# A change to a kernel

A Trainium2 kernel in Tile for eight cores. Each change is traced through the code before it is run; then its result is given, and at the end why.

## The kernel

This version passes the check below.

~~~python
from concourse import bass, mybir
F32 = mybir.dt.float32
BF16 = mybir.dt.bfloat16
I32 = mybir.dt.int32
ACT = mybir.ActivationFunctionType
ALU = mybir.AluOpType
B = 4
N = 100
D = 320
H = 20
J = 361
JP = 366
CTX = 192
EPS = 1e-5
CH = ((0, 128), (128, 96), (224, 96))
HEAD0 = (0, 8, 14)
NPAIR = (4, 3, 3)
PP = (((0, 0), (0, 1)), ((0, 2), (0, 3)), ((1, 0), (1, 1)), ((1, 2), (2, 0)), ((2, 1), (2, 2)))
JT = (121, 120, 120)
def input_shard_spec():
    b8 = ("core_a", "core_b", "hbm")
    return {"x": (b8, None, None), "ctx_768": (b8, None, None)}
def kernel(tc, ins, outs):
    nc = tc.nc
    out = outs[0]
    P = "L0_xattn_"
    from contextlib import ExitStack
    with ExitStack() as es:
        const = es.enter_context(tc.sbuf_pool(name="const", bufs=1))
        work = es.enter_context(tc.sbuf_pool(name="work", bufs=2))
        ps_s = es.enter_context(tc.psum_pool(name="ps_s", bufs=2))
        ps_o = es.enter_context(tc.psum_pool(name="ps_o", bufs=2))
        ps_m = es.enter_context(tc.psum_pool(name="ps_m", bufs=2))
        x0 = const.tile([N, B, D], BF16, name="x0")
        xv = ins["x"][:, :, :].rearrange("b n d -> n b d")
        vec = const.tile([32, D], BF16, name="vec")
        w = {}
        def load_w(key, bias=None):
            t = const.tile([128, 3, D], BF16, name="w_" + key)
            src = ins[P + key]
            nc.sync.dma_start(out=t[:, 0, :], in_=src[0:128, :])
            nc.sync.dma_start(out=t[0:96, 1:3, :], in_=src[128:320, :].rearrange("(c p) n -> p c n", p=96))
            if bias is not None:
                nc.gpsimd.dma_start(out=t[96:97, 2, :], in_=ins[P + bias][None, :])
            w[key] = t
        nc.sync.dma_start(out=x0[:, 0:2, :], in_=xv[:, 0:2, :])
        for i, k in enumerate(("n1_g", "n1_b", "n2_g", "n2_b", "n3_g", "n3_b")):
            nc.gpsimd.dma_start(out=vec[i:i + 1, :], in_=ins[P + k][None, :])
        load_w("q1")
        load_w("k1")
        load_w("v1")
        nc.sync.dma_start(out=x0[:, 2:4, :], in_=xv[:, 2:4, :])
        ctx = const.tile([128, B, 3, CTX], BF16, name="ctx")
        nc.vector.memset(ctx[96:128, :, :, :], 0.0)
        nc.sync.dma_start(
            out=ctx[0:120, :, :, :].rearrange("p b t c -> p b (t c)"),
            in_=ins["ctx_768"][:, 0:360, :].rearrange("b (p t) c -> p b (t c)", t=3))
        nc.sync.dma_start(out=ctx[120:121, :, 0, :],
                          in_=ins["ctx_768"][:, 360:361, :].rearrange("b o c -> o b c"))
        wk2 = const.tile([96, 2, D], BF16, name="wk2")
        wv2 = const.tile([96, 2, D], BF16, name="wv2")
        nc.sync.dma_start(out=wk2[:], in_=ins[P + "k2"][:, :].rearrange("(c p) n -> p c n", p=96))
        nc.sync.dma_start(out=wv2[:], in_=ins[P + "v2"][:, :].rearrange("(c p) n -> p c n", p=96))
        load_w("o1_w", "o1_b")
        load_w("q2")
        load_w("o2_w", "o2_b")
        w1 = const.tile([128, 3, 2560], BF16, name="w1")
        nc.sync.dma_start(out=w1[:, 0, :], in_=ins[P + "ff_w1"][0:128, :])
        nc.sync.dma_start(out=w1[0:96, 1:3, :],
                          in_=ins[P + "ff_w1"][128:320, :].rearrange("(c p) n -> p c n", p=96))
        nc.gpsimd.dma_start(out=w1[96:97, 2, :], in_=ins[P + "ff_b1"][None, :])
        w2 = const.tile([128, 10, D], BF16, name="w2")
        nc.sync.dma_start(out=w2[:], in_=ins[P + "ff_w2"][:, :].rearrange("(c p) n -> p c n", p=128))
        b2 = const.tile([N, D], BF16, name="b2")
        nc.gpsimd.dma_start(out=b2[:], in_=ins[P + "ff_b2"][None, :].broadcast_to([N, D]))
        ident = const.tile([128, 128], BF16, name="ident")
        nc.vector.memset(ident[:], 0.0)
        nc.gpsimd.affine_select(out=ident[:], in_=ident[:], compare_op=ALU.not_equal, fill=1.0,
                                base=0, pattern=[[-1, 128]], channel_multiplier=1)
        pidx = const.tile([128, 1], I32, name="pidx")
        nc.gpsimd.iota(pidx[:], pattern=[[0, 1]], base=0, channel_multiplier=1)
        par_i = const.tile([128, 1], I32, name="par_i")
        nc.vector.tensor_scalar(par_i[:], pidx[:], 4, 1, op0=ALU.logical_shift_right, op1=ALU.bitwise_and)
        mask = const.tile([128, 2], F32, name="mask")
        nc.vector.tensor_copy(mask[:, 1:2], par_i[:])
        nc.vector.tensor_scalar(mask[:, 0:1], mask[:, 1:2], -1.0, 1.0, op0=ALU.mult, op1=ALU.add)
        mhalf = const.tile([N, 2], F32, name="mhalf")
        nc.vector.memset(mhalf[:], -0.5)
        v1 = [const.tile([128, H, 17], BF16, name=f"v1_{b}") for b in range(B)]
        v2 = [const.tile([128, 3, H, 17], BF16, name=f"v2_{b}") for b in range(B)]
        for b in range(B):
            nc.gpsimd.memset(v1[b][:, :, 16:17], 1.0)
            nc.gpsimd.memset(v2[b][:, :, :, 16:17], 1.0)
        pt = [const.tile([128, 2, 432], BF16, name=f"pt{i}") for i in range(4)]
        for t in pt:
            nc.gpsimd.memset(t[:, :, 400:432], 0.0)
        pt_n = [0]
        gb = const.tile([128, 3, 6], F32, name="gb")
        pv = ps_m.tile([128, 3, 32], BF16, tag="m", name="pv")
        for m, (c0, cn) in enumerate(CH):
            nc.tensor.transpose(pv[0:cn, m, 0:6], vec[0:6, c0:c0 + cn], ident[0:6, 0:6])
        nc.vector.tensor_copy(gb[:, 0, :], pv[:, 0, 0:6])
        nc.vector.tensor_copy(gb[0:96, 1:3, :], pv[0:96, 1:3, 0:6])
        ctxT = const.tile([96, 2, B, JP], BF16, name="ctxT")
        k2T = const.tile([128, 3, B, JP], BF16, name="k2T")
        def ctx_prep(b):
            for c in range(2):
                p = ps_m.tile([128, 512], BF16, tag="m", name="pctx")
                for t in range(3):
                    nc.tensor.transpose(p[0:96, t * 122:(t + 1) * 122],
                                        ctx[0:122, b, t, c * 96:(c + 1) * 96], ident[0:122, 0:122])
                nc.vector.tensor_copy(ctxT[:, c, b, :], p[0:96, 0:JP])
            for m, (c0, cn) in enumerate(CH):
                p = ps_m.tile([128, 512], F32, tag="m", name="pk2")
                for c in range(2):
                    nc.tensor.matmul(p[0:cn, 0:JP], wk2[:, c, c0:c0 + cn], ctxT[:, c, b, :],
                                     start=c == 0, stop=c == 1)
                nc.vector.tensor_copy(k2T[0:cn, m, b, :], p[0:cn, 0:JP])
            for t in range(3):
                p = ps_m.tile([128, 512], F32, tag="m", name="pv2")
                for c in range(2):
                    nc.tensor.matmul(p[0:122, 0:D], ctxT[:, c, b, t * 122:(t + 1) * 122], wv2[:, c, :],
                                     start=c == 0, stop=c == 1)
                nc.scalar.copy(v2[b][0:121, t, :, 0:16],
                               p[0:121, 0:D].rearrange("p (h d) -> p h d", h=H))
        def ln_T(xs, hT, li, ones):
            mv = work.tile([N, 2, 2], F32, name="mv")
            for i in range(2):
                st = work.tile([N, 6], F32, name="st")
                nc.vector.bn_stats(st[:], xs[i])
                nc.vector.bn_aggr(mv[:, i, :], st[:])
            ve = work.tile([N, 2], F32, name="ve")
            nc.vector.tensor_scalar(ve[:], mv[:, :, 1], EPS, None, op0=ALU.add)
            rs = work.tile([N, 2], F32, name="rs")
            nc.gpsimd.tensor_tensor(rs[:], ve[:], mhalf[:], op=ALU.pow)
            p = ps_m.tile([128, 3, 256], BF16, tag="m", name="pln")
            for i in range(2):
                z = work.tile([N, D], BF16, name="z")
                nc.vector.tensor_scalar(z[:], xs[i], mv[:, i, 0:1], rs[:, i:i + 1],
                                        op0=ALU.subtract, op1=ALU.mult)
                for m, (c0, cn) in enumerate(CH):
                    nc.tensor.transpose(p[0:cn, m, i * N:(i + 1) * N], z[:, c0:c0 + cn], ident[0:N, 0:N])
            for m, (c0, cn) in enumerate(CH):
                nc.vector.tensor_scalar(hT[0:cn, m, :], p[0:cn, m, 0:200],
                                        gb[0:cn, m, 2 * li:2 * li + 1], gb[0:cn, m, 2 * li + 1:2 * li + 2],
                                        op0=ALU.mult, op1=ALU.add)
        def q_proj(wq, hT, qp):
            for m, (c0, cn) in enumerate(CH):
                p = ps_m.tile([128, 512], F32, tag="m", name="pq")
                for k, (_, kn) in enumerate(CH):
                    nc.tensor.matmul(p[0:cn, 0:200], wq[0:kn, k, c0:c0 + cn], hT[0:kn, k, :],
                                     start=k == 0, stop=k == 2)
                for par in range(2):
                    nc.vector.tensor_scalar(qp[0:cn, m, :, par, :],
                                            p[0:cn, 0:200].rearrange("p (b n) -> p b n", b=2),
                                            mask[0:cn, par:par + 1], None, op0=ALU.mult)
        def scores(units, kT, nj, qp, vsel, po):
            started = set()
            for pairs, blocks in units:
                s = ps_s.tile([128, 2, 512], F32, tag="s", name="s")
                for t, (m, g) in enumerate(pairs):
                    for i, (b, j0, jn, _) in enumerate(blocks):
                        nc.tensor.matmul(s[0:nj, t, i * 200:(i + 1) * 200],
                                         kT(m, b, g, j0), qp[32 * g:32 * g + 32, m, b, :, :].rearrange("p a n -> p (a n)"),
                                         start=True, stop=True, tile_position=(32 * g, 0))
                pe = pt[pt_n[0] % len(pt)]
                pt_n[0] += 1
                nc.scalar.activation(pe[0:nj, :, 0:400], s[0:nj, :, 0:400], ACT.Exp, scale=0.25)
                for i, (b, j0, jn, vt) in enumerate(blocks):
                    for t, (m, g) in enumerate(pairs):
                        for par in range(2):
                            h = HEAD0[m] + 2 * g + par
                            o = i * 200 + par * 100
                            nc.tensor.matmul(po[b][:, h * 17:h * 17 + 17], pe[0:jn, t, o:o + 128], vt[0:jn, h, :],
                                             start=b not in started, stop=True, skip_group_check=True)
                            started.add(b)
        def attn_out(po, wo, aT, res, xout):
            p = ps_m.tile([128, 3, 256], BF16, tag="m", name="pat")
            for i in range(2):
                ov = po[i][0:N, 0:340].rearrange("p (h e) -> p h e", e=17)
                r = work.tile([N, H], F32, name="r")
                nc.vector.reciprocal(r[:], ov[:, :, 16])
                a = work.tile([N, H, 16], BF16, name="a")
                nc.vector.tensor_tensor(a[:], ov[:, :, 0:16], r[:].unsqueeze(2).broadcast_to([N, H, 16]), op=ALU.mult)
                af = a[:].rearrange("p h e -> p (h e)")
                for m, (c0, cn) in enumerate(CH):
                    nc.tensor.transpose(p[0:cn, m, i * N:(i + 1) * N], af[:, c0:c0 + cn], ident[0:N, 0:N])
            nc.vector.tensor_copy(aT[:, 0, :], p[:, 0, 0:200])
            nc.vector.tensor_copy(aT[0:96, 1:3, :], p[0:96, 1:3, 0:200])
            for i in range(2):
                q = ps_m.tile([128, 512], F32, tag="m", name="po_")
                for k, kn in enumerate((128, 96, 97)):
                    nc.tensor.matmul(q[0:N, 0:D], aT[0:kn, k, i * N:(i + 1) * N], wo[0:kn, k, :],
                                     start=k == 0, stop=k == 2)
                nc.vector.tensor_tensor(xout[:, i, :], q[0:N, 0:D], res[i], op=ALU.add)
        every = const.tile([N, 8, B, D], BF16, name="every")
        mine = const.tile([N, B, D], BF16, name="mine")
        G = range(2)
        h1T = [const.tile([128, 3, 200], BF16, name=f"h1T{g}") for g in G]
        h2T = [const.tile([128, 3, 200], BF16, name=f"h2T{g}") for g in G]
        h3T = [const.tile([128, 3, 200], BF16, name=f"h3T{g}") for g in G]
        a1T = [const.tile([128, 3, 200], BF16, name=f"a1T{g}") for g in G]
        a2T = [const.tile([128, 3, 200], BF16, name=f"a2T{g}") for g in G]
        for g in G:
            for t in (h3T[g], a1T[g], a2T[g]):
                nc.gpsimd.memset(t[96:97, 2, :], 1.0)
        k1T = [const.tile([128, 3, 200], BF16, name=f"k1T{g}") for g in G]
        q1p = [const.tile([128, 3, 2, 2, N], BF16, name=f"q1p{g}") for g in G]
        q2p = [const.tile([128, 3, 2, 2, N], BF16, name=f"q2p{g}") for g in G]
        x1 = [const.tile([N, 2, D], F32, name=f"x1_{g}") for g in G]
        x2 = [const.tile([N, 2, D], F32, name=f"x2_{g}") for g in G]
        x3 = [const.tile([N, 2, D], F32, name=f"x3_{g}") for g in G]
        ffT = [const.tile([128, 10, 200], BF16, name=f"ffT{g}") for g in G]
        def self_attn(g):
            ln_T([x0[:, 2 * g, :], x0[:, 2 * g + 1, :]], h1T[g], 0, False)
            q_proj(w["q1"], h1T[g], q1p[g])
            for m, (c0, cn) in enumerate(CH):
                p = ps_m.tile([128, 512], F32, tag="m", name="pk")
                for k, (_, kn) in enumerate(CH):
                    nc.tensor.matmul(p[0:cn, 0:200], w["k1"][0:kn, k, c0:c0 + cn], h1T[g][0:kn, k, :],
                                     start=k == 0, stop=k == 2)
                nc.vector.tensor_copy(k1T[g][0:cn, m, :], p[0:cn, 0:200])
            for i in range(2):
                p = ps_m.tile([128, 512], F32, tag="m", name="pv1")
                for k, (_, kn) in enumerate(CH):
                    nc.tensor.matmul(p[0:N, 0:D], h1T[g][0:kn, k, i * N:(i + 1) * N], w["v1"][0:kn, k, :],
                                     start=k == 0, stop=k == 2)
                nc.scalar.copy(v1[2 * g + i][0:N, :, 0:16], p[0:N, 0:D].rearrange("p (h d) -> p h d", h=H))
            po = [ps_o.tile([128, 512], F32, tag="o", name=f"o{i}") for i in range(2)]
            units = [(pp, [(i, 0, N, v1[2 * g + i]) for i in range(2)]) for pp in PP]
            scores(units, lambda m, b, rg, j0: k1T[g][32 * rg:32 * rg + 32, m, b * N:(b + 1) * N], N, q1p[g], None, po)
            attn_out(po, w["o1_w"], a1T[g], [x0[:, 2 * g + i, :] for i in range(2)], x1[g])
        def cross_q(g):
            ln_T([x1[g][:, i, :] for i in range(2)], h2T[g], 1, False)
            q_proj(w["q2"], h2T[g], q2p[g])
        def cross_attn(g):
            po = [ps_o.tile([128, 512], F32, tag="o", name=f"o{i}") for i in range(2)]
            units = []
            for kk in range(3):
                blocks = []
                for idx in (2 * kk, 2 * kk + 1):
                    b, t = divmod(idx, 3)
                    blocks.append((b, t * 122, JT[t], v2[2 * g + b][:, t]))
                for pp in PP:
                    units.append((pp, blocks))
            scores(units, lambda m, b, rg, j0: k2T[32 * rg:32 * rg + 32, m, 2 * g + b, j0:j0 + 121],
                   121, q2p[g], None, po)
            attn_out(po, w["o2_w"], a2T[g], [x1[g][:, i, :] for i in range(2)], x2[g])
        def ffn(g):
            ln_T([x2[g][:, i, :] for i in range(2)], h3T[g], 2, True)
            for i in range(2):
                nc.gpsimd.tensor_tensor(x3[g][:, i, :], x2[g][:, i, :], b2[:], op=ALU.add)
            for mt in range(5):
                p = ps_s.tile([128, 2, 512], F32, tag="s", name="pff")
                for ag in (1, 0):
                    for u in range(2):
                        c0 = ag * 1280 + (2 * mt + u) * 128
                        for k, kn in enumerate((128, 96, 97)):
                            nc.tensor.matmul(p[:, ag, u * 200:(u + 1) * 200], w1[0:kn, k, c0:c0 + 128], h3T[g][0:kn, k, :],
                                             start=k == 0, stop=k == 2)
                ge = work.tile([128, 400], BF16, name="ge")
                nc.scalar.activation(ge[:], p[:, 1, 0:400], ACT.Gelu)
                nc.vector.tensor_tensor(ffT[g][:, 2 * mt:2 * mt + 2, :].rearrange("p u n -> p (u n)"), p[:, 0, 0:400], ge[:], op=ALU.mult)
            for i in range(2):
                p = ps_m.tile([128, 512], F32, tag="m", name="py")
                for k in range(10):
                    nc.tensor.matmul(p[0:N, 0:D], ffT[g][:, k, i * N:(i + 1) * N], w2[:, k, :],
                                     start=k == 0, stop=k == 9)
                nc.vector.tensor_tensor(mine[:, 2 * g + i, :], p[0:N, 0:D], x3[g][:, i, :], op=ALU.add)
        self_attn(0)
        self_attn(1)
        cross_q(0)
        for b in range(B):
            ctx_prep(b)
        cross_attn(0)
        cross_q(1)
        cross_attn(1)
        ffn(0)
        ffn(1)
        with tc.collective(replica_groups=[list(range(8))], shared_outs=[every[:]], sems=1) as cc:
            (recv,) = cc.sems
            inc = cc.remote_dma_broadcast_einops(
                every[:].rearrange("p r b d -> p r (b d)"), mine[:].rearrange("p b d -> p (b d)"),
                remote_sem=recv, repeat="R p f -> S p R f")
            cc.wait_inc(recv, inc, acquire=[every[:]])
        for r in range(8):
            eng = nc.sync if r % 2 == 0 else nc.scalar
            eng.dma_start(out=out[4 * r:4 * r + 4, :, :].rearrange("b n d -> n b d"), in_=every[:, r])
~~~

## The check

Each version is built for the chip and then run in the instruction-level simulator with its race detector on. The run must end, and the outputs must be finite and agree with the reference within bounds. A version can fail by a data race, a semaphore race, a deadlock, NaN or inf, wrong values, a read of memory that it has not written, or a refusal by the build. The simulator fills memory that was never written with NaN and refuses most reads of bytes that still belong to an earlier tile. Tile gives a tile its slot at its first write; tiles of one tag take their slots in the order in which the code first writes them, while other ready work may be reordered; a deadlock over slots is found when the kernel is built.

## Change 1, to the kernel above

~~~diff
--- before.py
+++ after.py
@@ -1,22 +1,30 @@
+from contextlib import ExitStack
 from concourse import bass, mybir
 F32 = mybir.dt.float32
 BF16 = mybir.dt.bfloat16
 I32 = mybir.dt.int32
 ACT = mybir.ActivationFunctionType
 ALU = mybir.AluOpType
+ENG = mybir.EngineType
 B = 4
 N = 100
 D = 320
+DP = 384
 H = 20
-J = 361
 JP = 366
 CTX = 192
 EPS = 1e-5
-CH = ((0, 128), (128, 96), (224, 96))
-HEAD0 = (0, 8, 14)
-NPAIR = (4, 3, 3)
-PP = (((0, 0), (0, 1)), ((0, 2), (0, 3)), ((1, 0), (1, 1)), ((1, 2), (2, 0)), ((2, 1), (2, 2)))
 JT = (121, 120, 120)
+U_SELF = (
+    ((0, ((0, 0), (1, 0))), (1, ((0, 0), (1, 0)))),
+    ((2, ((0, 0), (1, 0))), (3, ((0, 0), (1, 0)))),
+    ((0, ((2, 0),)), (1, ((2, 0),))),
+)
+_BL = [(m, t) for m in range(3) for t in range(3)]
+U_CROSS = tuple(
+    ((ga, tuple(bl[i:i + 2])), (ga + 1, tuple(bl[i:i + 2])))
+    for ga, bl in ((0, _BL), (2, _BL[:6])) for i in range(0, len(bl), 2)
+)
 def input_shard_spec():
     b8 = ("core_a", "core_b", "hbm")
     return {"x": (b8, None, None), "ctx_768": (b8, None, None)}
@@ -24,55 +32,52 @@
     nc = tc.nc
     out = outs[0]
     P = "L0_xattn_"
-    from contextlib import ExitStack
     with ExitStack() as es:
         const = es.enter_context(tc.sbuf_pool(name="const", bufs=1))
-        work = es.enter_context(tc.sbuf_pool(name="work", bufs=2))
+        work = es.enter_context(tc.sbuf_pool(name="work", bufs=3))
         ps_s = es.enter_context(tc.psum_pool(name="ps_s", bufs=2))
         ps_o = es.enter_context(tc.psum_pool(name="ps_o", bufs=2))
         ps_m = es.enter_context(tc.psum_pool(name="ps_m", bufs=2))
+        es.enter_context(tc.manual_schedule(engines={ENG.Activation}))
         x0 = const.tile([N, B, D], BF16, name="x0")
         xv = ins["x"][:, :, :].rearrange("b n d -> n b d")
-        vec = const.tile([32, D], BF16, name="vec")
+        vec = const.tile([32, DP], BF16, name="vec")
         w = {}
-        def load_w(key, bias=None):
-            t = const.tile([128, 3, D], BF16, name="w_" + key)
+        def load_w(eng, key, n=D):
+            t = const.tile([128, 3, max(n, DP)], BF16, name="w_" + key)
             src = ins[P + key]
-            nc.sync.dma_start(out=t[:, 0, :], in_=src[0:128, :])
-            nc.sync.dma_start(out=t[0:96, 1:3, :], in_=src[128:320, :].rearrange("(c p) n -> p c n", p=96))
-            if bias is not None:
-                nc.gpsimd.dma_start(out=t[96:97, 2, :], in_=ins[P + bias][None, :])
+            eng.dma_start(out=t[:, 0:2, 0:n], in_=src[0:256, :].rearrange("(c p) n -> p c n", p=128))
+            eng.dma_start(out=t[0:64, 2, 0:n], in_=src[256:320, :])
             w[key] = t
+        nc.gpsimd.memset(vec[:, :], 0.0)
         nc.sync.dma_start(out=x0[:, 0:2, :], in_=xv[:, 0:2, :])
         for i, k in enumerate(("n1_g", "n1_b", "n2_g", "n2_b", "n3_g", "n3_b")):
-            nc.gpsimd.dma_start(out=vec[i:i + 1, :], in_=ins[P + k][None, :])
-        load_w("q1")
-        load_w("k1")
-        load_w("v1")
+            (nc.sync if i < 2 else nc.gpsimd).dma_start(out=vec[i:i + 1, 0:D], in_=ins[P + k][None, :])
+        ctx = const.tile([128, B, 3, CTX], BF16, name="ctx")
+        nc.gpsimd.memset(ctx[96:128, :, :, :], 0.0)
+        load_w(nc.scalar, "q1")
+        load_w(nc.scalar, "k1")
+        load_w(nc.scalar, "v1")
+        cv = ins["ctx_768"]
+        nc.sync.dma_start(
+            out=ctx[0:120, 0:2, :, :].rearrange("p b t c -> p b (t c)"),
+            in_=cv[0:2, 0:360, :].rearrange("b (p t) c -> p b (t c)", t=3))
+        nc.sync.dma_start(out=ctx[120:121, :, 0, :], in_=cv[:, 360:361, :].rearrange("b o c -> o b c"))
+        wk2 = const.tile([96, 2, DP], BF16, name="wk2")
+        wv2 = const.tile([96, 2, D], BF16, name="wv2")
+        nc.sync.dma_start(out=wk2[:, :, 0:D], in_=ins[P + "k2"][:, :].rearrange("(c p) n -> p c n", p=96))
+        nc.sync.dma_start(out=wv2[:], in_=ins[P + "v2"][:, :].rearrange("(c p) n -> p c n", p=96))
         nc.sync.dma_start(out=x0[:, 2:4, :], in_=xv[:, 2:4, :])
-        ctx = const.tile([128, B, 3, CTX], BF16, name="ctx")
-        nc.vector.memset(ctx[96:128, :, :, :], 0.0)
+        load_w(nc.sync, "o1_w")
+        load_w(nc.sync, "q2")
         nc.sync.dma_start(
-            out=ctx[0:120, :, :, :].rearrange("p b t c -> p b (t c)"),
-            in_=ins["ctx_768"][:, 0:360, :].rearrange("b (p t) c -> p b (t c)", t=3))
-        nc.sync.dma_start(out=ctx[120:121, :, 0, :],
-                          in_=ins["ctx_768"][:, 360:361, :].rearrange("b o c -> o b c"))
-        wk2 = const.tile([96, 2, D], BF16, name="wk2")
-        wv2 = const.tile([96, 2, D], BF16, name="wv2")
-        nc.sync.dma_start(out=wk2[:], in_=ins[P + "k2"][:, :].rearrange("(c p) n -> p c n", p=96))
-        nc.sync.dma_start(out=wv2[:], in_=ins[P + "v2"][:, :].rearrange("(c p) n -> p c n", p=96))
-        load_w("o1_w", "o1_b")
-        load_w("q2")
-        load_w("o2_w", "o2_b")
-        w1 = const.tile([128, 3, 2560], BF16, name="w1")
-        nc.sync.dma_start(out=w1[:, 0, :], in_=ins[P + "ff_w1"][0:128, :])
-        nc.sync.dma_start(out=w1[0:96, 1:3, :],
-                          in_=ins[P + "ff_w1"][128:320, :].rearrange("(c p) n -> p c n", p=96))
-        nc.gpsimd.dma_start(out=w1[96:97, 2, :], in_=ins[P + "ff_b1"][None, :])
+            out=ctx[0:120, 2:4, :, :].rearrange("p b t c -> p b (t c)"),
+            in_=cv[2:4, 0:360, :].rearrange("b (p t) c -> p b (t c)", t=3))
+        load_w(nc.sync, "o2_w")
+        load_w(nc.sync, "ff_w1", 2560)
         w2 = const.tile([128, 10, D], BF16, name="w2")
         nc.sync.dma_start(out=w2[:], in_=ins[P + "ff_w2"][:, :].rearrange("(c p) n -> p c n", p=128))
         b2 = const.tile([N, D], BF16, name="b2")
-        nc.gpsimd.dma_start(out=b2[:], in_=ins[P + "ff_b2"][None, :].broadcast_to([N, D]))
         ident = const.tile([128, 128], BF16, name="ident")
         nc.vector.memset(ident[:], 0.0)
         nc.gpsimd.affine_select(out=ident[:], in_=ident[:], compare_op=ALU.not_equal, fill=1.0,
@@ -84,205 +89,228 @@
         mask = const.tile([128, 2], F32, name="mask")
         nc.vector.tensor_copy(mask[:, 1:2], par_i[:])
         nc.vector.tensor_scalar(mask[:, 0:1], mask[:, 1:2], -1.0, 1.0, op0=ALU.mult, op1=ALU.add)
-        mhalf = const.tile([N, 2], F32, name="mhalf")
+        mhalf = const.tile([N, 1], F32, name="mhalf")
         nc.vector.memset(mhalf[:], -0.5)
+        wk2p = wk2
+        nc.gpsimd.memset(wk2p[:, :, D:DP], 0.0)
+        for k in ("q1", "k1", "q2"):
+            nc.gpsimd.memset(w[k][:, :, D:DP], 0.0)
+        for k in ("q1", "k1", "v1"):
+            nc.vector.memset(w[k][64:128, 2, :], 0.0)
+        zt = [const.tile([N, DP], BF16, name=f"z{i}") for i in range(4)]
+        at = [const.tile([N, DP], BF16, name=f"a{i}") for i in range(4)]
+        for t in zt + at:
+            nc.gpsimd.memset(t[:, D + 1:DP], 0.0)
+            nc.gpsimd.memset(t[:, D:D + 1], 1.0)
+        for k, bk in (("o1_w", "o1_b"), ("q2", None), ("o2_w", "o2_b"), ("ff_w1", "ff_b1")):
+            nc.gpsimd.memset(w[k][64:128, 2, :], 0.0)
+            if bk is not None:
+                nc.gpsimd.dma_start(out=w[k][64:65, 2, 0:ins[P + bk].shape[0]], in_=ins[P + bk][None, :])
+        nc.gpsimd.dma_start(out=b2[:], in_=ins[P + "ff_b2"][None, :].broadcast_to([N, D]))
+        z_n = [0, 0]
         v1 = [const.tile([128, H, 17], BF16, name=f"v1_{b}") for b in range(B)]
         v2 = [const.tile([128, 3, H, 17], BF16, name=f"v2_{b}") for b in range(B)]
+        pt = [const.tile([128, 2, 432], BF16, name=f"pt{i}") for i in range(4)]
+        for t in pt:
+            nc.gpsimd.memset(t[:, :, 200:432], 0.0)
         for b in range(B):
             nc.gpsimd.memset(v1[b][:, :, 16:17], 1.0)
             nc.gpsimd.memset(v2[b][:, :, :, 16:17], 1.0)
-        pt = [const.tile([128, 2, 432], BF16, name=f"pt{i}") for i in range(4)]
-        for t in pt:
-            nc.gpsimd.memset(t[:, :, 400:432], 0.0)
         pt_n = [0]
-        gb = const.tile([128, 3, 6], F32, name="gb")
-        pv = ps_m.tile([128, 3, 32], BF16, tag="m", name="pv")
-        for m, (c0, cn) in enumerate(CH):
-            nc.tensor.transpose(pv[0:cn, m, 0:6], vec[0:6, c0:c0 + cn], ident[0:6, 0:6])
-        nc.vector.tensor_copy(gb[:, 0, :], pv[:, 0, 0:6])
-        nc.vector.tensor_copy(gb[0:96, 1:3, :], pv[0:96, 1:3, 0:6])
-        ctxT = const.tile([96, 2, B, JP], BF16, name="ctxT")
-        k2T = const.tile([128, 3, B, JP], BF16, name="k2T")
-        def ctx_prep(b):
+        gb = const.tile([128, 3, 8], F32, name="gb")
+        pv = ps_m.tile([128, 3, 8], BF16, tag="m", name="pv")
+        for m in range(3):
+            nc.tensor.transpose(pv[:, m, 0:6], vec[0:6, m * 128:(m + 1) * 128], ident[0:6, 0:6])
+        nc.vector.tensor_copy(gb[:, :, 0:6], pv[:, :, 0:6])
+        ctxT = [const.tile([96, 2, JP], BF16, name=f"ctxT{b}") for b in range(B)]
+        k2T = [const.tile([128, 3, JP], BF16, name=f"k2T{b}") for b in range(B)]
+        every = [const.tile([N, 8, D], BF16, name=f"every{b}") for b in range(B)]
+        mine = [const.tile([N, D], BF16, name=f"mine{b}") for b in range(B)]
+        def per_b(shape, dt, name):
+            return [const.tile(shape, dt, name=f"{name}{b}") for b in range(B)]
+        hT = [per_b([128, 3, N], BF16, f"h{i}T") for i in range(3)]
+        aT = [per_b([128, 3, N], BF16, f"a{i}T") for i in range(2)]
+        k1T = per_b([128, 3, N], BF16, "k1T")
+        qp = [per_b([128, 3, 2, N], BF16, f"q{i}p") for i in range(2)]
+        x1 = per_b([N, D], F32, "x1_")
+        x2 = per_b([N, D], F32, "x2_")
+        x3 = per_b([N, D], F32, "x3_")
+        ffT = per_b([128, 10, N], BF16, "ffT")
+        xin = [x0[:, b, :] for b in range(B)]
+        def ctx_prep(b, act_v):
             for c in range(2):
                 p = ps_m.tile([128, 512], BF16, tag="m", name="pctx")
                 for t in range(3):
                     nc.tensor.transpose(p[0:96, t * 122:(t + 1) * 122],
                                         ctx[0:122, b, t, c * 96:(c + 1) * 96], ident[0:122, 0:122])
-                nc.vector.tensor_copy(ctxT[:, c, b, :], p[0:96, 0:JP])
-            for m, (c0, cn) in enumerate(CH):
+                nc.vector.tensor_copy(ctxT[b][:, c, :], p[0:96, 0:JP])
+            for m in range(3):
                 p = ps_m.tile([128, 512], F32, tag="m", name="pk2")
                 for c in range(2):
-                    nc.tensor.matmul(p[0:cn, 0:JP], wk2[:, c, c0:c0 + cn], ctxT[:, c, b, :],
+                    nc.tensor.matmul(p[:, 0:JP], wk2[:, c, m * 128:(m + 1) * 128], ctxT[b][:, c, :],
                                      start=c == 0, stop=c == 1)
-                nc.vector.tensor_copy(k2T[0:cn, m, b, :], p[0:cn, 0:JP])
+                nc.vector.tensor_copy(k2T[b][:, m, :], p[:, 0:JP])
             for t in range(3):
                 p = ps_m.tile([128, 512], F32, tag="m", name="pv2")
                 for c in range(2):
-                    nc.tensor.matmul(p[0:122, 0:D], ctxT[:, c, b, t * 122:(t + 1) * 122], wv2[:, c, :],
+                    nc.tensor.matmul(p[0:122, 0:D], ctxT[b][:, c, t * 122:(t + 1) * 122], wv2[:, c, :],
                                      start=c == 0, stop=c == 1)
-                nc.scalar.copy(v2[b][0:121, t, :, 0:16],
-                               p[0:121, 0:D].rearrange("p (h d) -> p h d", h=H))
-        def ln_T(xs, hT, li, ones):
-            mv = work.tile([N, 2, 2], F32, name="mv")
-            for i in range(2):
-                st = work.tile([N, 6], F32, name="st")
-                nc.vector.bn_stats(st[:], xs[i])
-                nc.vector.bn_aggr(mv[:, i, :], st[:])
-            ve = work.tile([N, 2], F32, name="ve")
-            nc.vector.tensor_scalar(ve[:], mv[:, :, 1], EPS, None, op0=ALU.add)
-            rs = work.tile([N, 2], F32, name="rs")
+                o, i = v2[b][0:122, t, :, 0:16], p[0:122, 0:D].rearrange("p (h d) -> p h d", h=H)
+                if act_v:
+                    nc.scalar.copy(o, i)
+                else:
+                    nc.vector.tensor_copy(o, i)
+        def ln_T(x, h, li):
+            st = work.tile([N, 6], F32, name="st")
+            mv = work.tile([N, 2], F32, name="mv")
+            nc.vector.bn_stats(st[:], x)
+            nc.vector.bn_aggr(mv[:], st[:])
+            ve = work.tile([N, 1], F32, name="ve")
+            nc.vector.tensor_scalar(ve[:], mv[:, 1:2], EPS, None, op0=ALU.add)
+            rs = work.tile([N, 1], F32, name="rs")
             nc.gpsimd.tensor_tensor(rs[:], ve[:], mhalf[:], op=ALU.pow)
-            p = ps_m.tile([128, 3, 256], BF16, tag="m", name="pln")
-            for i in range(2):
-                z = work.tile([N, D], BF16, name="z")
-                nc.vector.tensor_scalar(z[:], xs[i], mv[:, i, 0:1], rs[:, i:i + 1],
-                                        op0=ALU.subtract, op1=ALU.mult)
-                for m, (c0, cn) in enumerate(CH):
-                    nc.tensor.transpose(p[0:cn, m, i * N:(i + 1) * N], z[:, c0:c0 + cn], ident[0:N, 0:N])
-            for m, (c0, cn) in enumerate(CH):
-                nc.vector.tensor_scalar(hT[0:cn, m, :], p[0:cn, m, 0:200],
-                                        gb[0:cn, m, 2 * li:2 * li + 1], gb[0:cn, m, 2 * li + 1:2 * li + 2],
-                                        op0=ALU.mult, op1=ALU.add)
-        def q_proj(wq, hT, qp):
-            for m, (c0, cn) in enumerate(CH):
-                p = ps_m.tile([128, 512], F32, tag="m", name="pq")
-                for k, (_, kn) in enumerate(CH):
-                    nc.tensor.matmul(p[0:cn, 0:200], wq[0:kn, k, c0:c0 + cn], hT[0:kn, k, :],
+            z = zt[z_n[0] % 4]
+            z_n[0] += 1
+            nc.vector.tensor_scalar(z[:, 0:D], x, mv[:, 0:1], rs[:], op0=ALU.subtract, op1=ALU.mult)
+            p = ps_m.tile([128, 3, N], BF16, tag="m", name="pln")
+            for m in range(3):
+                nc.tensor.transpose(p[:, m, :], z[:, m * 128:(m + 1) * 128], ident[0:N, 0:N])
+            nc.vector.tensor_scalar(h[:, 0, :], p[:, 0, :], gb[:, 0, 2 * li:2 * li + 1],
+                                    gb[:, 0, 2 * li + 1:2 * li + 2], op0=ALU.mult, op1=ALU.add)
+            nc.vector.tensor_scalar(h[:, 1, :], p[:, 1, :], gb[:, 1, 2 * li:2 * li + 1],
+                                    gb[:, 1, 2 * li + 1:2 * li + 2], op0=ALU.mult, op1=ALU.add)
+            nc.vector.tensor_scalar(h[:, 2, :], p[:, 2, :], gb[:, 2, 2 * li:2 * li + 1],
+                                    gb[:, 2, 2 * li + 1:2 * li + 2], op0=ALU.mult, op1=ALU.add)
+        def proj_T(wt, h):
+            p = ps_m.tile([128, 3, N], F32, tag="m", name="pq")
+            for m in range(3):
+                for k in range(3):
+                    nc.tensor.matmul(p[:, m, :], wt[:, k, m * 128:(m + 1) * 128], h[:, k, :],
                                      start=k == 0, stop=k == 2)
-                for par in range(2):
-                    nc.vector.tensor_scalar(qp[0:cn, m, :, par, :],
-                                            p[0:cn, 0:200].rearrange("p (b n) -> p b n", b=2),
-                                            mask[0:cn, par:par + 1], None, op0=ALU.mult)
-        def scores(units, kT, nj, qp, vsel, po):
-            started = set()
-            for pairs, blocks in units:
+            return p
+        def q_evac(p, q):
+            nc.vector.tensor_tensor(
+                q[:], p[:].unsqueeze(2).broadcast_to([128, 3, 2, N]),
+                mask[:].unsqueeze(1).unsqueeze(3).broadcast_to([128, 3, 2, N]), op=ALU.mult)
+        def scores(units, kT, vt, q, po):
+            first = True
+            nj = 122 if units is U_CROSS else N
+            for unit in units:
                 s = ps_s.tile([128, 2, 512], F32, tag="s", name="s")
-                for t, (m, g) in enumerate(pairs):
-                    for i, (b, j0, jn, _) in enumerate(blocks):
-                        nc.tensor.matmul(s[0:nj, t, i * 200:(i + 1) * 200],
-                                         kT(m, b, g, j0), qp[32 * g:32 * g + 32, m, b, :, :].rearrange("p a n -> p (a n)"),
-                                         start=True, stop=True, tile_position=(32 * g, 0))
+                nb = len(unit[0][1])
+                for i in range(nb):
+                    for t, (g, blocks) in enumerate(unit):
+                        m, j = blocks[i]
+                        nc.tensor.matmul(
+                            s[0:nj, t, i * 200:(i + 1) * 200], kT[32 * g:32 * g + 32, m, j * 122:j * 122 + nj],
+                            q[32 * g:32 * g + 32, m, :, :].rearrange("p a n -> p (a n)"),
+                            start=True, stop=True, tile_position=(32 * g, 0))
                 pe = pt[pt_n[0] % len(pt)]
                 pt_n[0] += 1
-                nc.scalar.activation(pe[0:nj, :, 0:400], s[0:nj, :, 0:400], ACT.Exp, scale=0.25)
-                for i, (b, j0, jn, vt) in enumerate(blocks):
-                    for t, (m, g) in enumerate(pairs):
+                nc.scalar.activation(pe[0:nj, :, 0:200 * nb], s[0:nj, :, 0:200 * nb], ACT.Exp, scale=0.25)
+                for t, (g, blocks) in enumerate(unit):
+                    for i, (m, j) in enumerate(blocks):
+                        jn = JT[j] if units is U_CROSS else N
                         for par in range(2):
-                            h = HEAD0[m] + 2 * g + par
+                            h = 8 * m + 2 * g + par
                             o = i * 200 + par * 100
-                            nc.tensor.matmul(po[b][:, h * 17:h * 17 + 17], pe[0:jn, t, o:o + 128], vt[0:jn, h, :],
-                                             start=b not in started, stop=True, skip_group_check=True)
-                            started.add(b)
-        def attn_out(po, wo, aT, res, xout):
-            p = ps_m.tile([128, 3, 256], BF16, tag="m", name="pat")
-            for i in range(2):
-                ov = po[i][0:N, 0:340].rearrange("p (h e) -> p h e", e=17)
-                r = work.tile([N, H], F32, name="r")
-                nc.vector.reciprocal(r[:], ov[:, :, 16])
-                a = work.tile([N, H, 16], BF16, name="a")
-                nc.vector.tensor_tensor(a[:], ov[:, :, 0:16], r[:].unsqueeze(2).broadcast_to([N, H, 16]), op=ALU.mult)
-                af = a[:].rearrange("p h e -> p (h e)")
-                for m, (c0, cn) in enumerate(CH):
-                    nc.tensor.transpose(p[0:cn, m, i * N:(i + 1) * N], af[:, c0:c0 + cn], ident[0:N, 0:N])
-            nc.vector.tensor_copy(aT[:, 0, :], p[:, 0, 0:200])
-            nc.vector.tensor_copy(aT[0:96, 1:3, :], p[0:96, 1:3, 0:200])
-            for i in range(2):
-                q = ps_m.tile([128, 512], F32, tag="m", name="po_")
-                for k, kn in enumerate((128, 96, 97)):
-                    nc.tensor.matmul(q[0:N, 0:D], aT[0:kn, k, i * N:(i + 1) * N], wo[0:kn, k, :],
-                                     start=k == 0, stop=k == 2)
-                nc.vector.tensor_tensor(xout[:, i, :], q[0:N, 0:D], res[i], op=ALU.add)
-        every = const.tile([N, 8, B, D], BF16, name="every")
-        mine = const.tile([N, B, D], BF16, name="mine")
-        G = range(2)
-        h1T = [const.tile([128, 3, 200], BF16, name=f"h1T{g}") for g in G]
-        h2T = [const.tile([128, 3, 200], BF16, name=f"h2T{g}") for g in G]
-        h3T = [const.tile([128, 3, 200], BF16, name=f"h3T{g}") for g in G]
-        a1T = [const.tile([128, 3, 200], BF16, name=f"a1T{g}") for g in G]
-        a2T = [const.tile([128, 3, 200], BF16, name=f"a2T{g}") for g in G]
-        for g in G:
-            for t in (h3T[g], a1T[g], a2T[g]):
-                nc.gpsimd.memset(t[96:97, 2, :], 1.0)
-        k1T = [const.tile([128, 3, 200], BF16, name=f"k1T{g}") for g in G]
-        q1p = [const.tile([128, 3, 2, 2, N], BF16, name=f"q1p{g}") for g in G]
-        q2p = [const.tile([128, 3, 2, 2, N], BF16, name=f"q2p{g}") for g in G]
-        x1 = [const.tile([N, 2, D], F32, name=f"x1_{g}") for g in G]
-        x2 = [const.tile([N, 2, D], F32, name=f"x2_{g}") for g in G]
-        x3 = [const.tile([N, 2, D], F32, name=f"x3_{g}") for g in G]
-        ffT = [const.tile([128, 10, 200], BF16, name=f"ffT{g}") for g in G]
-        def self_attn(g):
-            ln_T([x0[:, 2 * g, :], x0[:, 2 * g + 1, :]], h1T[g], 0, False)
-            q_proj(w["q1"], h1T[g], q1p[g])
-            for m, (c0, cn) in enumerate(CH):
-                p = ps_m.tile([128, 512], F32, tag="m", name="pk")
-                for k, (_, kn) in enumerate(CH):
-                    nc.tensor.matmul(p[0:cn, 0:200], w["k1"][0:kn, k, c0:c0 + cn], h1T[g][0:kn, k, :],
-                                     start=k == 0, stop=k == 2)
-                nc.vector.tensor_copy(k1T[g][0:cn, m, :], p[0:cn, 0:200])
-            for i in range(2):
-                p = ps_m.tile([128, 512], F32, tag="m", name="pv1")
-                for k, (_, kn) in enumerate(CH):
-                    nc.tensor.matmul(p[0:N, 0:D], h1T[g][0:kn, k, i * N:(i + 1) * N], w["v1"][0:kn, k, :],
-                                     start=k == 0, stop=k == 2)
-                nc.scalar.copy(v1[2 * g + i][0:N, :, 0:16], p[0:N, 0:D].rearrange("p (h d) -> p h d", h=H))
-            po = [ps_o.tile([128, 512], F32, tag="o", name=f"o{i}") for i in range(2)]
-            units = [(pp, [(i, 0, N, v1[2 * g + i]) for i in range(2)]) for pp in PP]
-            scores(units, lambda m, b, rg, j0: k1T[g][32 * rg:32 * rg + 32, m, b * N:(b + 1) * N], N, q1p[g], None, po)
-            attn_out(po, w["o1_w"], a1T[g], [x0[:, 2 * g + i, :] for i in range(2)], x1[g])
-        def cross_q(g):
-            ln_T([x1[g][:, i, :] for i in range(2)], h2T[g], 1, False)
-            q_proj(w["q2"], h2T[g], q2p[g])
-        def cross_attn(g):
-            po = [ps_o.tile([128, 512], F32, tag="o", name=f"o{i}") for i in range(2)]
-            units = []
-            for kk in range(3):
-                blocks = []
-                for idx in (2 * kk, 2 * kk + 1):
-                    b, t = divmod(idx, 3)
-                    blocks.append((b, t * 122, JT[t], v2[2 * g + b][:, t]))
-                for pp in PP:
-                    units.append((pp, blocks))
-            scores(units, lambda m, b, rg, j0: k2T[32 * rg:32 * rg + 32, m, 2 * g + b, j0:j0 + 121],
-                   121, q2p[g], None, po)
-            attn_out(po, w["o2_w"], a2T[g], [x1[g][:, i, :] for i in range(2)], x2[g])
-        def ffn(g):
-            ln_T([x2[g][:, i, :] for i in range(2)], h3T[g], 2, True)
-            for i in range(2):
-                nc.gpsimd.tensor_tensor(x3[g][:, i, :], x2[g][:, i, :], b2[:], op=ALU.add)
-            for mt in range(5):
+                            v = vt[0:jn, j, h, :] if units is U_CROSS else vt[0:jn, h, :]
+                            nc.tensor.matmul(po[:, h * 17:h * 17 + 17], pe[0:jn, t, o:o + 128], v,
+                                             start=first, stop=True, skip_group_check=True)
+                            first = False
+        def attn_out(po, wo, aTt, res, xout):
+            ov = po[0:N, 0:340].rearrange("p (h e) -> p h e", e=17)
+            r = work.tile([N, H], F32, name="r")
+            nc.vector.reciprocal(r[:], ov[:, :, 16])
+            a = at[z_n[1] % 4]
+            z_n[1] += 1
+            nc.vector.tensor_tensor(a[:, 0:D].rearrange("p (h e) -> p h e", e=16), ov[:, :, 0:16],
+                                    r[:].unsqueeze(2).broadcast_to([N, H, 16]), op=ALU.mult)
+            p = ps_m.tile([128, 3, N], BF16, tag="m", name="pat")
+            for m in range(3):
+                nc.tensor.transpose(p[:, m, :], a[:, m * 128:(m + 1) * 128], ident[0:N, 0:N])
+            nc.vector.tensor_copy(aTt[:], p[:])
+            q = ps_m.tile([128, 512], F32, tag="m", name="po_")
+            for k in range(3):
+                nc.tensor.matmul(q[0:N, 0:D], aTt[:, k, :], wo[:, k, 0:D], start=k == 0, stop=k == 2)
+            nc.vector.tensor_tensor(xout, q[0:N, 0:D], res, op=ALU.add)
+        def S1(b):
+            h = hT[0][b]
+            ln_T(xin[b], h, 0)
+            q_evac(proj_T(w["q1"], h), qp[0][b])
+            p = proj_T(w["k1"], h)
+            nc.vector.tensor_copy(k1T[b][:], p[:])
+            p = ps_m.tile([128, 512], F32, tag="m", name="pv1")
+            for k in range(3):
+                nc.tensor.matmul(p[0:N, 0:D], h[:, k, :], w["v1"][:, k, 0:D], start=k == 0, stop=k == 2)
+            nc.scalar.copy(v1[b][0:N, :, 0:16], p[0:N, 0:D].rearrange("p (h d) -> p h d", h=H))
+        def A1(b):
+            po = ps_o.tile([128, 512], F32, tag="o", name="o")
+            scores(U_SELF, k1T[b], v1[b], qp[0][b], po)
+            return po
+        def O1(b, po):
+            attn_out(po, w["o1_w"], aT[0][b], xin[b], x1[b][:])
+            ln_T(x1[b][:], hT[1][b], 1)
+            q_evac(proj_T(w["q2"], hT[1][b]), qp[1][b])
+        def A2(b):
+            po = ps_o.tile([128, 512], F32, tag="o", name="o")
+            scores(U_CROSS, k2T[b], v2[b], qp[1][b], po)
+            return po
+        def O2(b, po):
+            attn_out(po, w["o2_w"], aT[1][b], x1[b][:], x2[b][:])
+            ln_T(x2[b][:], hT[2][b], 2)
+            nc.vector.memset(hT[2][b][64:65, 2, :], 1.0)
+            nc.gpsimd.tensor_tensor(x3[b][:], x2[b][:], b2[:], op=ALU.add)
+        def F(b):
+            for half in range(2):
                 p = ps_s.tile([128, 2, 512], F32, tag="s", name="pff")
                 for ag in (1, 0):
-                    for u in range(2):
-                        c0 = ag * 1280 + (2 * mt + u) * 128
-                        for k, kn in enumerate((128, 96, 97)):
-                            nc.tensor.matmul(p[:, ag, u * 200:(u + 1) * 200], w1[0:kn, k, c0:c0 + 128], h3T[g][0:kn, k, :],
+                    for u in range(5):
+                        c0 = ag * 1280 + (5 * half + u) * 128
+                        for k in range(3):
+                            nc.tensor.matmul(p[:, ag, u * N:(u + 1) * N], w["ff_w1"][:, k, c0:c0 + 128], hT[2][b][:, k, :],
                                              start=k == 0, stop=k == 2)
-                ge = work.tile([128, 400], BF16, name="ge")
-                nc.scalar.activation(ge[:], p[:, 1, 0:400], ACT.Gelu)
-                nc.vector.tensor_tensor(ffT[g][:, 2 * mt:2 * mt + 2, :].rearrange("p u n -> p (u n)"), p[:, 0, 0:400], ge[:], op=ALU.mult)
-            for i in range(2):
-                p = ps_m.tile([128, 512], F32, tag="m", name="py")
-                for k in range(10):
-                    nc.tensor.matmul(p[0:N, 0:D], ffT[g][:, k, i * N:(i + 1) * N], w2[:, k, :],
-                                     start=k == 0, stop=k == 9)
-                nc.vector.tensor_tensor(mine[:, 2 * g + i, :], p[0:N, 0:D], x3[g][:, i, :], op=ALU.add)
-        self_attn(0)
-        self_attn(1)
-        cross_q(0)
+                ge = work.tile([128, 500], BF16, name="ge")
+                nc.scalar.activation(ge[:], p[:, 1, 0:500], ACT.Gelu)
+                nc.vector.tensor_tensor(ffT[b][:, 5 * half:5 * half + 5, :].rearrange("p u n -> p (u n)"),
+                                        p[:, 0, 0:500], ge[:], op=ALU.mult)
+            p = ps_m.tile([128, 512], F32, tag="m", name="py")
+            for k in range(10):
+                nc.tensor.matmul(p[0:N, 0:D], ffT[b][:, k, :], w2[:, k, :], start=k == 0, stop=k == 9)
+            nc.vector.tensor_tensor(mine[b][:], p[0:N, 0:D], x3[b][:], op=ALU.add)
+        S1(0)
+        S1(1)
+        oa0 = A1(0)
+        oa1 = A1(1)
+        O1(0, oa0)
+        ctx_prep(0, True)
+        O1(1, oa1)
+        S1(2)
+        ob0 = A2(0)
+        ctx_prep(1, False)
+        S1(3)
+        oa2 = A1(2)
+        O2(0, ob0)
+        ob1 = A2(1)
+        O1(2, oa2)
+        oa3 = A1(3)
+        ctx_prep(2, False)
+        O2(1, ob1)
+        ob2 = A2(2)
+        O1(3, oa3)
+        ctx_prep(3, False)
+        F(0)
+        F(1)
+        ob3 = A2(3)
+        O2(2, ob2)
+        O2(3, ob3)
+        F(2)
+        F(3)
+        with tc.collective(replica_groups=[list(range(8))], shared_outs=[e[:] for e in every], sems=B) as cc:
+            for b in range(B):
+                inc = cc.remote_dma_broadcast_einops(
+                    every[b][:], mine[b][:], remote_sem=cc.sems[b], repeat="R p f -> S p R f")
+                cc.wait_inc(cc.sems[b], inc, acquire=[every[b][:]])
         for b in range(B):
-            ctx_prep(b)
-        cross_attn(0)
-        cross_q(1)
-        cross_attn(1)
-        ffn(0)
-        ffn(1)
-        with tc.collective(replica_groups=[list(range(8))], shared_outs=[every[:]], sems=1) as cc:
-            (recv,) = cc.sems
-            inc = cc.remote_dma_broadcast_einops(
-                every[:].rearrange("p r b d -> p r (b d)"), mine[:].rearrange("p b d -> p (b d)"),
-                remote_sem=recv, repeat="R p f -> S p R f")
-            cc.wait_inc(recv, inc, acquire=[every[:]])
-        for r in range(8):
-            eng = nc.sync if r % 2 == 0 else nc.scalar
-            eng.dma_start(out=out[4 * r:4 * r + 4, :, :].rearrange("b n d -> n b d"), in_=every[:, r])
+            eng = nc.sync if b % 2 == 0 else nc.scalar
+            eng.dma_start(out=out[:, :, :].rearrange("(r b) n d -> b n r d", b=B)[b], in_=every[b][:])
~~~

### Trace

1. The diff, in order.
 - Constants: `CH`, `HEAD0`, `PP` go; `DP = 384`, `U_SELF`, `_BL`, `U_CROSS` come.
 - Pools: `work` goes to bufs=3; Activation is placed under `tc.manual_schedule`.
 - Loads: chunks of 128, 128, 64 rows; three weights load from `nc.scalar`; two `vec` rows move to `nc.sync`; `ctx` loads in halves.
 - Pads: memsets on `vec`, `w`, `wk2`, `zt`, `at`, `pt`; biases move to row 64 of chunk 2.
 - Tiles become per batch: `ctxT`, `k2T`, `every`, `mine`, `hT`, `aT`, `qp`.
 - `ln_T`, `proj_T`, `q_evac`, `scores`, `attn_out`, `F` and the stage order are rewritten.
 - Collective: four broadcasts, four semaphores, four output DMAs.

2. Head map. Head h owns dims 16h to 16h+15, so `h = 8 * m + 2 * g + par` is right for 128-row chunks. `U_SELF` covers g 0,1 with m 0,1, then g 2,3 with m 0,1, then g 0,1 with m 2: heads 0-15, then 16-19. In `U_CROSS`, ga=0 has nine blocks in units of 2,2,2,2,1; ga=2 has six in 2,2,2. Each (m, t) meets each existing head once. Twenty heads with three context tiles are covered.

3. Padded weights. `load_w` writes `t[:, 0:2, 0:n]` and `t[0:64, 2, 0:n]`. Unwritten are rows 64-127 of chunk 2 and columns 320-383. For q1 and k1, both are zeroed by `nc.vector.memset(w[k][64:128, 2, :], 0.0)` and the gpsimd column memset. q2 gets the column memset and the later row memset. v1, o1_w and o2_w lack the column memset in rows 0-63, but they are read only as `0:D`. ff_w1 is 2560 wide, with rows 64-127 zeroed before its bias. `wk2[:, :, D:DP]` is zeroed. Every byte read has a writer.

4. Padded activations. Does the one in column 320 of `z` leak into q or k? After transposition it is row 64 of chunk 2. There `gb` comes from `vec[0:6, 320]`, zeroed by `nc.gpsimd.memset(vec[:, :], 0.0)`, so 1·0+0 = 0. Rows 65-127 are 0 as well. For the FFN, `nc.vector.memset(hT[2][b][64:65, 2, :], 1.0)` follows `ln_T` and meets `ff_b1` in row 64. For the attention output, `at` column 320 is 1, is copied whole by `nc.vector.tensor_copy(aTt[:], p[:])`, and meets `o1_b` or `o2_b` in row 64. Biases count once.

5. Transposes into PSUM. `pln` and `pat` put m at byte offsets 0, 200, 400 with 100 bf16 elements; `pv` at 0, 16, 32 with 6; `pctx` at 0, 244, 488 with 122. All starts are multiples of 4 and all runs are even, so the paired 2-byte writes the Trainium skill describes on its PSUM page land at their own addresses. The reads cover only written columns, and `z[:, 256:384]` fills all 128 output rows.

6. `proj_T` puts three groups in one bank: 300 fp32, 1200 bytes. Each m runs k=0,1,2 to its end before the next start. The next start clears bits and not data, as the PSUM page states, so finished sums survive. `F` uses 500 of 512 columns per bank with the same order; c0 reaches 1280+9·128 and ends at 2560.

7. `q_evac` operands: p strides are (100,3),(0,2),(1,100), the mask's (0,3),(1,2),(0,100), and the output is dense. That is three free dims, with one PSUM input and one SBUF input. Could the rank be refused? The DVE state page names the layout as three 3-D patterns, and the SBUF page takes partitions through a separate channel count, so three free dims fit. The values are q masked by bit 4 of the partition, which is the head parity in a 32-row group.

8. Scores and row tiles. Slot t of `s` is one bank. First unit: g=0 writes bank t=0 at columns 0-199 and later 200-399; g=1 writes bank t=1. A unit with ga=2 gives g=2 to bank 0 and g=3 to bank 1. No bank holds two row tiles within a unit, so the warning about different row tiles sharing a bank does not bite. The slot's next unit rewrites those bytes after the Exp has read them, a dependency Tile tracks.

9. Cross indices: `j * 122 + 122` ends at 366 = JP. `ctx` rows 120 and 121 are read by `ctx[0:122, ...]`. Row 120 at t=0 is loaded; the rest are zero from the memset of 96:128. The PV products take `JT` rows, 121, 120, 120, so padding keys never enter the sum. `k2T` has all 366 columns for all 128 rows. Self uses j=0, nj=100.

10. `pt` reads. With nb=1, o=100 reads columns 100-227. Columns 0-199 were just written on rows 0 to nj-1. Columns 200-227 hold the memset zero or a finite old Exp and feed only output partitions 100-127, which `po[0:N, ...]` never reads. With nb=2, o=300 reads to 427; 400-431 remain zero. No NaN arises here.

11. Accumulation in `po`: the first PV matmul has M=128 and start, clearing the whole bank. Later heads overwrite once, then add for t=1 and t=2. `first` is reset per call and each call has its own tile.

12. Slots of "o": A1(0), A1(1) hold two; O1(0), O1(1) free them; A2(0), A1(2); O2(0) frees before A2(1); O1(2) before A1(3); O2(1) before A2(2); O1(3) before A2(3). Never more than two live. PSUM banks: 4+2+2 = 8.

13. Does Activation in program order close a cycle? Take `ctx_prep(0, True)`: `pv2` holds an "m" slot until an Activation copy behind A1(1)'s Exps. Those Exps need "s" tiles, whose matmuls need earlier "m" tiles only. S1's `pv1` copy likewise precedes its own A1. In the middle, A2(0) needs `qp[1][0]` and `k2T[0]`, both earlier. At the end A2(3) follows O1(3) and `ctx_prep(3, False)`. Each slot is awarded in code order and Activation follows that order, so every wait points backwards.

14. Dtype of the moved `vec` DMAs. Rows 0 and 1 now go by `nc.sync` into bf16, and a cast is SWDGE-only by the DMA page. Are n1_g and n1_b bf16? The passing code loads x, ctx and all matrices into bf16 tiles from `nc.sync`, so those inputs are bf16; the vectors only ever went by gpsimd. Their dtype is not printed. This is a remaining refusal risk, though vectors kept in a different dtype from the rest would be unusual.

15. Space. The main consts come to roughly 160 KB: weights 29, `every` 20, x1-x3 15, and the rest smaller. `work` adds about 4 KB. The limit of about 208 KiB is far off.

16. Collective. Each b has its own `cc.sems[b]`, its own `every[b]`, and a wait acquiring that tile, so no increment of one b meets another's wait. All cores run the same order, so a core waiting on b=0 has already sent b=0. Output: `"(r b) n d -> b n r d"` indexed at b gives row 4r+b, shape [100, 8, 320], matching `every[b]` and the batch sharding.

17. Weighing. Numerics, padding, slots and semaphores close. The riskiest new access is the full-128-row read of chunk 2, closed by the memsets of `w[k][64:128, 2, :]` and by the zeroed `vec`. The residual doubt is the unseen dtype in step 14 and the builder's handling of manual scheduling. The forecast is a pass.

Verdict before the run: it passes the check (chance of passing: 82 in 100).

### Result

The version passed the check.

## Why change 1 passed

A near version read memory that it had not written, or went out of bounds:

~~~text
concourse.bass_interp.WorkerFailure: Worker process crashed during simulation: 1 (exit code 1), 2 (exit code 1), 3 (exit code 1), 4 (exit code 1), 5 (exit code 1), 6 (exit code 1), 7 (exit code 1), 8 (exit code 1)
Worker 1 raised RuntimeError: Attempt to read data for sbuf tensor pt2_218 (id: 43) accessed memory that's partially uninitialized
(The other workers' errors are in this exception's `raised`, and on stderr.)
~~~

From that version to this one:

~~~diff
--- before.py
+++ after.py
@@ -113,5 +113,5 @@
         pt = [const.tile([128, 2, 432], BF16, name=f"pt{i}") for i in range(4)]
         for t in pt:
-            nc.gpsimd.memset(t[:, :, 400:432], 0.0)
+            nc.gpsimd.memset(t[:, :, 200:432], 0.0)
         for b in range(B):
             nc.gpsimd.memset(v1[b][:, :, 16:17], 1.0)
~~~

The weak place is the third unit of `U_SELF`, which has one block per row group. It takes `pt2` on that buffer's first use, because `pt_n` is then 2. Its Exp writes `pe[0:nj, :, 0:200 * nb]`, columns 0-199, while the PV matmul for `par` 1 has o = 100 and reads `pe[0:jn, t, o:o + 128]`, columns 100-227. Columns 200-227 have only one possible writer at that time, `nc.gpsimd.memset(t[:, :, 200:432], 0.0)`. They feed output partitions 100-127 only, which `po[0:N, 0:340]` does not read, so their value is harmless, but they must be written.

The near version clears only 400:432, and its message names `pt2_218` as "partially uninitialized". That is the first buffer whose first user has nb = 1; `pt0` and `pt1` first receive two blocks, columns 0-399, and read no further than 427. The message names the tensor, not the reading instruction; but only PV matmuls read `pt`, and in that unit o = 0 reads columns 0-127, all written, so the read is the one with o = 100.

In the kernel before the change every unit had two blocks, so clearing 400:432 was enough. The deciding rule, that a read needs written bytes, comes from the check and the message.

On a chip. No chip run of this version is shown, and a pass in the simulator leaves that open.

The trace in hindsight. Step 10 decided it, with the right columns and partitions, though it did not single out `pt2`. Step 17 ranked another access first: "The riskiest new access is the full-128-row read of chunk 2". The near run points to the `pt` columns 200-227.

Step 3, "lack the column memset in rows 0-63", is short: columns 320-383 of chunks 0 and 1 are unwritten on all 128 rows too, still unread. Step 16, "a core waiting on b=0", is wrong: `cc.wait_inc` here holds no engine; later accesses of `every[b]`, such as the output DMA, wait for the count.

Step 14 rested on an unprinted dtype and step 13 partly on unseen manual scheduling; the pass settles both for the build and this simulator run.

To carry over. When units of work become unequal, take the shortest unit that is first to use each rotating buffer and compare the columns it writes with the widest fixed-width read; the one-time clear must cover the difference.
